# A change to a kernel

A Trainium2 kernel in raw Bass. Each change is traced through the code before it is run; then its result is given, and at the end why.

## The inputs

From the reference program:

~~~python
kernel_name = 'mk_conv_seq_d2_conv_nchw256_r4_748b8f'
~~~

The reference program's inputs, by name, type and shape:

~~~text
x: float32 [4, 64, 32, 32]
L0_conv_W_value: float32 [64, 64]
L0_conv_b_value: float32 [64]
L0_conv_W_off: float32 [64, 64]
L0_conv_b_off: float32 [64]
L0_conv_W_attn: float32 [64, 32]
L0_conv_b_attn: float32 [32]
L0_conv_W_out: float32 [64, 64]
L0_conv_b_out: float32 [64]
L1_conv_move0_bias: float32 [1, 64, 1, 1]
L1_conv_conv_w: float32 [64, 64, 3, 3]
L1_conv_bn_gamma: float32 [64]
L1_conv_bn_beta: float32 [64]
L1_conv_move1_bias: float32 [1, 64, 1, 1]
L1_conv_prelu_a: float32 [64]
L1_conv_move2_bias: float32 [1, 64, 1, 1]
~~~

## The kernel

This version passes the check below. Lines that stand in the diff are not repeated here, as marked.

~~~python
from contextlib import ExitStack
import numpy as np
import concourse.bass as bass
from concourse import mybir
F32 = mybir.dt.float32
BF16 = mybir.dt.bfloat16
I32 = mybir.dt.int32
ALU = mybir.AluOpType
ACT = mybir.ActivationFunctionType
AX = mybir.AxisListType
B, C, H, W = 4, 64, 32, 32
HEADS, POINTS = 8, 4
HD = C // HEADS
HP = HEADS * POINTS
NQ = H * W
PAIR = 2
G = B // PAIR
P = PAIR * C
YH = 2
RH = H // YH
HALF = RH * W
NCH = HALF // P
TAPS = 4
NT = TAPS * TAPS
TAP0 = -2
VP = W + TAPS
# ... lines 27 to 33 stand in the diff
    pos = np.linspace(0.0, 1.0, W) * W - 0.5 - j - second
    sel = np.zeros((P, P), np.float32)
    for g in range(G):
        for i in range(PAIR):
            for h in range(HEADS):
                row = g * C + i * HP + h * POINTS
                sel[row:row + POINTS, i * C + h * HD:i * C + (h + 1) * HD] = 1.0
    eye = np.eye(C)
    avg = np.block([[eye, eye], [eye, eye]]) * 0.5
    diff = np.block([[eye, -eye], [-eye, eye]]) * 0.5
    rows = [pos, j + second, -j, [-(TAP0 + k) for k in range(TAPS)], [0.5, -1.5]]
    rows = np.tile(np.concatenate(rows)[None], (P, 1))
    return np.concatenate([rows, sel, np.eye(P), avg, diff], 1).astype(np.float32)
c_pos, c_abs, c_neg = 0, W, 2 * W
c_tap = 3 * W
c_mid = c_tap + TAPS
c_sel = c_mid + 2
c_eye = c_sel + P
# ... lines 52 to 58 stand in the diff
            return ctx.enter_context(nc.sbuf_tensor(name, shape, dt))
        def sem(name):
# ... lines 61 to 79 stand in the diff
        ex = sb("ex", [P, YH, HALF])
        prob = sb("prob", [P, YH, HALF])
        lmax = sb("lmax", [P, YH, HALF // POINTS])
        lsum = sb("lsum", [P, YH, HALF // POINTS])
        lrec = sb("lrec", [P, YH, HALF // POINTS])
        AR = 4
        a = sb("a", [P, AR, HALF])
        PR = 8
        prod = sb("prod", [P, PR, G, HALF])
        sum2 = sb("sum2", [P, 2, 2, G, HALF])
        sum4 = sb("sum4", [P, 2, G, HALF])
        over = sb("over", [P, 2 * YH])
        overt = sb("overt", [P, 2, HALF])
        overs = sb("overs", [P, 2, HALF])
        flag = sb("flag", [1, 2])
        flagi = sb("flagi", [1, 1], I32)
        x1 = sb("x1", [P, G, NQ])
        sg = sb("sg", [P, G, CP, CP], BF16)
        wabs = sb("wabs", [P, K * K * C])
        bns = sb("bns", [P, G * YH, 6])
        mv = sb("mv", [P, 2])
        st = sb("st", [P, 16])
        spare = prod[:].rearrange("p r g n -> p (r g n)")
        def share(i, n, of=spare):
            return of[:, i * NQ:(i + n) * NQ]
        zz, zr, zq, res = (share(2 * i, 2).rearrange("p (g n) -> p g n", g=G) for i in range(4))
        gxy = share(0, 2).rearrange("p (d n) -> p d n", d=2)
        gt = share(2, 2).rearrange("p (d n) -> p d n", d=2)
        gatt, gay, ga = share(4, 1), share(5, 1), share(6, 1)
# ... lines 109 to 124 stand in the diff
        s_off = sem("offsets_ready")
        s_log = sem("logits_ready")
        s_v = sem("values_ready")
        s_vp = sem("values_stored")
        s_u = sem("positions_ready")
        s_abs = sem("abs_ready")
        s_hat = sem("hats_ready")
        s_exp = sem("exp_ready")
        s_max = sem("max_ready")
        s_sub = sem("sub_ready")
        s_sum = sem("sums_ready")
        s_rec = sem("recips_ready")
        s_prob = sem("probs_ready")
        s_att = sem("probs_turned")
        s_ay = sem("ay_ready")
        s_a = sem("tap_weights_ready")
        s_w = sem("spread_ready")
        s_p = sem("products_ready")
        s_s2 = sem("pair_sums_ready")
        s_s4 = sem("row_sums_ready")
# ... lines 145 to 150 stand in the diff
        s_x1 = sem("x1_ready")
        s_sg = sem("signs_ready")
        s_wc = sem("conv_weights_ready")
        s_wab = sem("abs_weights_ready")
        s_pre = sem("bn_constants")
        s_y = sem("conv_ready")
        s_bns = sem("bn_stats_done")
        s_mv = sem("bn_aggregated")
        s_pair = sem("bn_paired")
        s_st = sem("bn_steps")
        s_sd = sem("bn_root")
        s_k = sem("bn_scale_ready")
        s_z = sem("z_ready")
        s_r = sem("relu_ready")
        s_q = sem("line_ready")
        s_res = sem("result_ready")
        s_done = sem("stored")
        s_ga = sem("g_weights_ready")
        s_gw = sem("g_spread_ready")
        s_gt = sem("g_probs_turned")
        s_gd = sem("g_steps")
        s_gc = sem("g_accumulated")
        s_go = sem("g_projected")
        s_gx = sem("g_x1_ready")
        s_gs = sem("g_signs_ready")
        def chunk(t, g, yh):
            return t[:, g, yh * HALF:(yh + 1) * HALF]
        def rows(ap):
            return ap.rearrange("p (y x) -> p y x", x=W)
        def along(ap, d):
            n = ap.shape[1]
            return ap.unsqueeze(1).to_broadcast([P, RH, n]) if d == 0 else ap.unsqueeze(2).to_broadcast([P, n, W])
        def sel_of(g):
            return cst[g * C:(g + 1) * C, c_sel:c_sel + P]
        def v_window(g, yh, ky, kx):
            y0 = yh * RH + ky + yh
            r = vpad[:, g, y0:y0 + RH, kx:kx + W + 1]
            return bass.AP(r.tensor, r.offset, [r.ap[0], [VP, RH], [W // 2 + 1, 2], [1, W // 2]])
        def by_col_half(ap):
            return ap.rearrange("p (y a x) -> p y a x", a=2, x=W // 2)
# ... lines 191 to 200 stand in the diff
            n = 0
            for yh in range(YH):
                for g in range(G):
                    n += 1
                    sp.wait_ge(s_res, n)
                    dst = out[PAIR * g:PAIR * (g + 1)].rearrange("b c h w -> (b c) (h w)")
                    sp.dma_start(dst[:, yh * HALF:(yh + 1) * HALF], chunk(res, g, yh)).then_inc(s_done, 16)
            sp.wait_ge(s_done, 16 * G * YH)
        @block.tensor
        def _(pe):
            def offsets(yh):
                for d in range(2):
# ... lines 213 to 221 stand in the diff
                        q = yh * HALF + n * P
                        mm = pe.matmul(ps_log[yh][:, at:at + C], xs[:, g, q:q + P], wp[:, 2, :], start=False,
                                       stop=(n == NCH - 1 and g == G - 1), skip_group_check=True)
                mm.then_inc(s_log, 1)
            def turn(yh):
                pe.wait_ge(s_prob, yh + 1)
                for n in range(NCH):
                    mm = pe.transpose(ps_att[yh][:, n * P:(n + 1) * P], prob[:, yh, n * P:(n + 1) * P], cst[:, c_eye:c_eye + P])
                mm.then_inc(s_att, 1)
            def spread(t):
                pe.wait_ge(s_a, t + 1)
                for g in range(G):
                    if t >= 2:
                        pe.wait_ge(s_p, 2 * (t - 2) + g + 1)
                    pe.matmul(ps_w[t % 2][g][:], sel_of(g), a[g * C:(g + 1) * C, t % AR, :], start=True, stop=True).then_inc(s_w, 1)
# ... lines 237 to 281 stand in the diff
                pe.wait_ge(s_x1, 4)
                for n in range(2 * NCH):
                    mm = pe.transpose(bank[n // NCH][:, (n % NCH) * P:(n % NCH + 1) * P],
                                      prob[:, n // NCH, (n % NCH) * P:(n % NCH + 1) * P], cst[:, c_eye:c_eye + P])
                mm.then_inc(s_gt, 1)
                with pe.Fori(0, NQ) as key:
                    pe.wait_ge(s_ga, key + 1)
                    for g in range(G):
                        for yh in range(YH):
                            mm = pe.matmul(bank[4 + 2 * yh + g][:], sel_of(g), ga[g * C:(g + 1) * C, yh * HALF:(yh + 1) * HALF],
                                           start=True, stop=True)
                    mm.then_inc(s_gw, 1)
                pe.wait_ge(s_gc, 1)
                for yh in range(YH):
                    for g in range(G):
                        mm = pe.matmul(ps_out[yh][g][:], wo[:], chunk(gacc, g, yh), start=True, stop=True)
                mm.then_inc(s_go, 1)
# ... lines 299 to 308 stand in the diff
                                       start=(k == 0), stop=(k == K * K - 1))
                    mm.then_inc(s_y, 1)
            pe.wait_ge(s_mv, 1)
            pe.matmul(bank[0][:, 0:2], cst[:, c_avg:c_avg + P], mv[:, 0:2], start=True, stop=True)
            pe.matmul(bank[0][:, 2:3], cst[:, c_dif:c_dif + P], mv[:, 0:1], start=True, stop=True,
# ... lines 314 to 357 stand in the diff
                    act.wait_ge(s_ov, n - 1)
                nc.scalar.activation(overt[:, n % 2, :], u[:, d, yh, :], ACT.Abs, bias=cst[:, c_mid:c_mid + 1]).then_inc(s_ov1, 1)
                act.wait_ge(s_ov1, n + 1)
                nc.scalar.activation(overs[:, n % 2, :], overt[:, n % 2, :], ACT.Relu, bias=cst[:, c_mid + 1:c_mid + 2],
                                     accum_out=over[:, n:n + 1]).then_inc(s_ov, 1)
            act.wait_ge(s_late, 48)
            act.wait_ge(s_zero, 3)
            for i in range(PAIR):
                at = slice(i * C, (i + 1) * C)
                nc.scalar.activation(wcb[at, :, at], wcf[at, :].rearrange("p (k c) -> p k c", k=K * K), ACT.Sign).then_inc(s_wc, 1)
            nc.scalar.activation(wabs[:], wab[:], ACT.Abs, accum_out=st[:, 0:1]).then_inc(s_wab, 1)
            act.wait_ge(s_zero, 4)
            act.wait_ge(s_wab, 1)
            def signs(wait_on, done):
                for n in range(G * YH):
# ... lines 373 to 379 stand in the diff
            with act.If(beyond > 0):
                signs(s_gx, s_gs)
            act.end_ifs()
            nc.scalar.activation(st[:, 14:15], ones[:, 0:1], ACT.Sqrt)
            act.wait_ge(s_st, 3)
            nc.scalar.activation(st[:, 8:9], st[:, 7:8], ACT.Sqrt).then_inc(s_sd, 1)
            act.wait_ge(s_k, 3)
            for n in range(G * YH):
                yh, g = divmod(n, G)
# ... lines 389 to 402 stand in the diff
                    if m >= 2:
                        pool.wait_ge(s_s4, m - 1)
                    pool.tensor_tensor(sum2[:, m % 2, j], prod[:, t % PR], prod[:, (t + 1) % PR], ALU.add).then_inc(s_s2, 1)
                pool.wait_ge(s_s2, 2 * m + 2)
                if m >= 2:
                    pool.wait_ge(s_o, m - 1)
                pool.tensor_tensor(sum4[:, m % 2], sum2[:, m % 2, 0], sum2[:, m % 2, 1], ALU.add).then_inc(s_s4, 1)
        @block.vector
        def _(dve):
            def positions(yh):
                for d in range(2):
# ... lines 414 to 420 stand in the diff
            def spread_points(ap):
                return ap.unsqueeze(2).to_broadcast([P, HALF // POINTS, POINTS])
            def softmax_head(yh):
                dve.wait_ge(s_log, yh + 1)
                nc.vector.tensor_reduce(lmax[:, yh, :], grouped(ps_log[yh][:]), AX.X, ALU.max).then_inc(s_max, 1)
                dve.wait_ge(s_max, yh + 1)
                nc.vector.tensor_tensor(grouped(lsub[:, yh, :]), grouped(ps_log[yh][:]), spread_points(lmax[:, yh, :]),
                                        ALU.subtract).then_inc(s_sub, 1)
            def softmax_tail(yh):
                dve.wait_ge(s_exp, yh + 1)
                nc.vector.tensor_reduce(lsum[:, yh, :], grouped(ex[:, yh, :]), AX.X, ALU.add).then_inc(s_sum, 1)
                dve.wait_ge(s_sum, yh + 1)
                nc.vector.reciprocal(lrec[:, yh, :], lsum[:, yh, :]).then_inc(s_rec, 1)
                dve.wait_ge(s_rec, yh + 1)
                nc.vector.tensor_tensor(grouped(prob[:, yh, :]), grouped(ex[:, yh, :]), spread_points(lrec[:, yh, :]),
                                        ALU.mult).then_inc(s_prob, 1)
            def attend(yh, ky):
                dve.wait_ge(s_att, yh + 1)
                dve.wait_ge(s_hat, (2 if ky == 0 else 5 + ky) if yh == 0 else 13 + ky)
                nc.vector.tensor_tensor(ay[:, yh, ky, :], ps_att[yh][:], hat[:, yh, TAPS + ky, :], ALU.mult).then_inc(s_ay, 1)
            def weight(t):
                yh, k = divmod(t, NT)
                ky, kx = divmod(k, TAPS)
                dve.wait_ge(s_ay, yh * TAPS + ky + 1)
                dve.wait_ge(s_hat, (1 if kx == 0 else 2 + kx) if yh == 0 else 9 + kx)
                if t >= AR:
                    dve.wait_ge(s_w, 2 * (t - AR + 1))
                nc.vector.tensor_tensor(a[:, t % AR, :], ay[:, yh, ky, :], hat[:, yh, kx, :], ALU.mult).then_inc(s_a, 1)
            def product(t):
                yh, k = divmod(t, NT)
                ky, kx = divmod(k, TAPS)
                if t == 0:
                    dve.wait_ge(s_vp, 4)
                if t >= PR:
                    dve.wait_ge(s_s2, (t - PR) // 2 + 1)
                for g in range(G):
# ... lines 457 to 506 stand in the diff
                for yh in range(YH):
                    nc.vector.tensor_copy(gatt[:, yh * HALF:(yh + 1) * HALF], bank[yh][:]).then_inc(s_gd, 1)
                    for d in range(2):
                        at = cst[:, c_abs:c_abs + W] if d == 0 else cst[:, c_abs + yh * RH:c_abs + (yh + 1) * RH]
                        nc.vector.tensor_tensor(rows(gxy[:, d, yh * HALF:(yh + 1) * HALF]), rows(u[:, d, yh, :]), along(at, d),
                                                ALU.add).then_inc(s_gd, 1)
                nc.vector.memset(gacc[:].rearrange("p g n -> p (g n)"), 0.0).then_inc(s_gd, 1)
                def general_hat(axis, key, times, into, base, done):
                    dve.wait_ge(s_gd, base)
                    nc.vector.tensor_scalar(gt[:, 0, :], gxy[:, axis, :], cst[:, bass.ds(c_neg + key, 1)], 1.0, ALU.add,
                                            ALU.add).then_inc(s_gd, 1)
                    dve.wait_ge(s_gd, base + 1)
                    nc.vector.tensor_scalar(gt[:, 1, :], gt[:, 0, :], -1.0, 2.0, ALU.mult, ALU.add).then_inc(s_gd, 1)
                    dve.wait_ge(s_gd, base + 2)
                    nc.vector.tensor_tensor(gt[:, 0, :], gt[:, 0, :], gt[:, 1, :], ALU.min).then_inc(s_gd, 1)
                    dve.wait_ge(s_gd, base + 3)
                    nc.vector.scalar_tensor_tensor(out=into, in0=gt[:, 0, :], scalar=0.0, in1=times, op0=ALU.max,
                                                   op1=ALU.mult).then_inc(done, 1)
                SETUP, PER_Y, PER_X = 7, 4, 3 + G * YH
                with dve.Fori(0, H) as key_y:
                    at_y = SETUP + key_y * (PER_Y + PER_X * W)
                    general_hat(1, key_y, gatt, gay, at_y, s_gd)
                    with dve.Fori(0, W) as key_x:
                        at_x = at_y + PER_Y + PER_X * key_x
                        general_hat(0, key_x, gay, ga, at_x, s_ga)
                        dve.wait_ge(s_gw, W * key_y + key_x + 1)
                        for g in range(G):
                            value = vpad[:, g].rearrange("p y x -> p (y x)")[
                                :, bass.ds(key_y * VP + key_x + (VP + 1) * -TAP0, 1)]
                            for yh in range(YH):
                                nc.vector.scalar_tensor_tensor(out=chunk(gacc, g, yh), in0=bank[4 + 2 * yh + g][:], scalar=value,
                                                               in1=chunk(gacc, g, yh), op0=ALU.mult, op1=ALU.add).then_inc(s_gd, 1)
                dve.wait_ge(s_gd, SETUP + H * (PER_Y + PER_X * W))
                dve.sem_inc(s_gc, 1)
                dve.wait_ge(s_go, 1)
                dve.wait_ge(s_sg, 4)
                for yh in range(YH):
# ... lines 544 to 550 stand in the diff
            nc.vector.bn_aggr(mv[:], bns[:].rearrange("p n s -> p (n s)")).then_inc(s_mv, 1)
            dve.wait_ge(s_pair, 1)
            nc.vector.tensor_copy(st[:, 9:12], bank[0][:, 0:3]).then_inc(s_st, 1)
            dve.wait_ge(s_st, 1)
            dve.wait_ge(s_pre, 5)
            nc.vector.scalar_tensor_tensor(out=st[:, 6:7], in0=st[:, 11:12], scalar=st[:, 11:12], in1=st[:, 10:11], op0=ALU.mult,
                                           op1=ALU.add).then_inc(s_st, 1)
            dve.wait_ge(s_st, 2)
            nc.vector.tensor_scalar(st[:, 7:8], st[:, 6:7], st[:, 2:3], BN_EPS, ALU.mult, ALU.add).then_inc(s_st, 1)
            dve.wait_ge(s_sd, 1)
            nc.vector.reciprocal(st[:, 6:7], st[:, 8:9]).then_inc(s_st, 1)
            dve.wait_ge(s_st, 4)
            nc.vector.scalar_tensor_tensor(out=st[:, 8:9], in0=st[:, 6:7], scalar=st[:, 6:7], in1=st[:, 7:8], op0=ALU.mult,
                                           op1=ALU.mult).then_inc(s_st, 1)
            dve.wait_ge(s_st, 5)
            nc.vector.tensor_scalar(st[:, 11:12], st[:, 8:9], -0.5, 1.5, ALU.mult, ALU.add).then_inc(s_st, 1)
            dve.wait_ge(s_st, 6)
            nc.vector.scalar_tensor_tensor(out=st[:, 10:11], in0=st[:, 11:12], scalar=st[:, 6:7], in1=st[:, 3:4], op0=ALU.mult,
                                           op1=ALU.mult).then_inc(s_k, 1)
            dve.wait_ge(s_k, 1)
# ... lines 571 to 577 stand in the diff
                                               op0=ALU.mult, op1=ALU.add).then_inc(s_z, 1)
            def prelu(n):
                yh, g = divmod(n, G)
                dve.wait_ge(s_r, n + 1)
                dve.wait_ge(s_q, n + 1)
                nc.vector.scalar_tensor_tensor(out=chunk(res, g, yh), in0=chunk(zr, g, yh), scalar=st[:, 5:6], in1=chunk(zq, g, yh),
                                               op0=ALU.mult, op1=ALU.add).then_inc(s_res, 1)
            for n in range(G * YH):
                scaled(n)
                if n >= 2:
                    prelu(n - 2)
            prelu(2)
            prelu(3)
def kernel(**inputs):
    import concourse.bacc as _bacc
    from concourse.bass_utils import run_bass_kernel_spmd as _run
    def get(name):
        return np.ascontiguousarray(inputs[name])
    def blocks(w):
        out = np.zeros((P, w.shape[1] * PAIR), w.dtype)
        for i in range(PAIR):
            out[i * w.shape[0]:(i + 1) * w.shape[0], i * w.shape[1]:(i + 1) * w.shape[1]] = w
        return out
    w_off = get("L0_conv_W_off").reshape(C, HP, 2)
    w_proj = np.stack([blocks(w_off[:, :, 0]), blocks(w_off[:, :, 1]), blocks(get("L0_conv_W_attn"))], 1)
    conv_w = get("L1_conv_conv_w")
    params = [get(n).reshape(C) for n in ("L0_conv_b_value", "L0_conv_b_out", "L1_conv_move0_bias", "L1_conv_bn_gamma",
                                          "L1_conv_bn_beta", "L1_conv_move1_bias", "L1_conv_prelu_a", "L1_conv_move2_bias")]
# ... lines 606 to 617 stand in the diff
    arrays = {n + "_dram": np.ascontiguousarray(v) for n, v in arrays.items()}
    nc = _bacc.Bacc("TRN2", target_bir_lowering=False, num_devices=1)
    args = [nc.dram_tensor(n, v.shape, F32, kind="ExternalInput").ap() for n, v in arrays.items()]
    args.append(nc.dram_tensor("out_dram", (B, C, H, W), F32, kind="ExternalOutput").ap())
    deformable_attention_then_binary_conv(nc, *args)
    r = _run(nc, [arrays], core_ids=[0])
    return r.results[0]["out_dram"]
~~~

## The check

Each version is built for the chip and then run in the instruction-level simulator with its race detector on. The run must end, and the outputs must be finite and agree with the reference within bounds. A version can fail by a data race, a semaphore race, a deadlock, NaN or inf, wrong values, a read of memory that it has not written, or a refusal by the build. The simulator fills memory that was never written with NaN and refuses most reads of bytes that still belong to an earlier tile.

## Change 1, to the kernel above

~~~diff
--- before.py
+++ after.py
@@ -27,7 +27,10 @@
 CP = W + 2
 K = 3
 BN_EPS = 1e-5
-NPRM = 8
+p_bv, p_bo, p_move0, p_gamma, p_beta, p_move1, p_prelu, p_move2 = range(8)
+p_off = 8
+p_att = p_off + 2
+NPRM = p_att + HP
 def constants():
     j = np.arange(W)
     second = (j >= W // 2).astype(np.float64)
@@ -52,7 +55,7 @@
 c_avg = c_eye + P
 c_dif = c_avg + P
 NCONST = c_dif + P
-def deformable_attention_then_binary_conv(nc, x, const, w_proj, w_value, w_out, b_attn, b_off, params, w_conv, w_abs, out):
+def deformable_attention_then_binary_conv(nc, x, const, w_in, w_out, params, w_conv, w_abs, out):
     ctx = ExitStack()
     with ctx:
         def sb(name, shape, dt=F32):
@@ -61,19 +64,18 @@
             return ctx.enter_context(nc.semaphore(name))
         xs = sb("xs", [P, G, NQ])
         cst = sb("cst", [P, NCONST])
-        wp = sb("wp", [P, 3, PAIR * HP])
-        wv = sb("wv", [P, P])
+        win = sb("win", [P, 3 * PAIR * HP + P])
+        wp = win[:, 0:3 * PAIR * HP].rearrange("p (k n) -> p k n", k=3)
+        wv = win[:, 3 * PAIR * HP:]
         wo = sb("wo", [P, P])
-        battn = sb("battn", [1, HP])
         ones = sb("ones", [P, P])
-        boff = sb("boff", [P, 2])
         prm = sb("prm", [P, NPRM])
         wcf = sb("wcf", [P, K * K * C])
         wab = sb("wab", [P, K * K * C])
         wcb = sb("wcb", [P, K * K, P], BF16)
         vpad = sb("vpad", [P, G, VP, VP])
         u = sb("u", [P, 2, YH, HALF])
-        tab = sb("tab", [P, 2, HALF])
+        tab = sb("tab", [P, 3, HALF])
         hat = sb("hat", [P, 2, 2 * TAPS, HALF])
         ay = sb("ay", [P, 2, TAPS, HALF])
         lsub = sb("lsub", [P, YH, HALF])
@@ -109,16 +111,16 @@
         gacc = share(0, 2, sum2[:].rearrange("p m j g n -> p (m j g n)")).rearrange("p (g n) -> p g n", g=G)
         bank = [ctx.enter_context(nc.psum_tensor(f"bank{i}", [P, HALF], F32)) for i in range(8)]
         ps_out = [[bank[0], bank[1]], [bank[2], bank[3]]]
-        ps_w = [[bank[6], bank[7]], [bank[4], bank[5]]]
+        ps_w = [[bank[4], bank[5]], [bank[6], bank[7]]]
         ps_y = [[bank[4], bank[5]], [bank[6], bank[7]]]
         ps_v = [[bank[0], bank[1]], [bank[2], bank[3]]]
         ps_off = [[bank[4], bank[5]], [bank[2], bank[3]]]
-        ps_log = [bank[6], bank[2]]
-        ps_att = [bank[4], bank[3]]
-        s_x = [sem(f"x_in{g}") for g in range(G)]
+        ps_log = [bank[6], bank[7]]
+        ps_att = [bank[0], bank[3]]
+        ps_flag = bank[2]
+        s_x = [sem(f"x_in{yh}") for yh in range(YH)]
         s_cst = sem("const_in")
-        s_wp = sem("proj_in")
-        s_wv = sem("value_w_in")
+        s_win = sem("weights_in")
         s_prm = sem("params_in")
         s_late = sem("late_weights_in")
         s_zero = sem("memsets_done")
@@ -145,6 +147,7 @@
         s_o = sem("projected")
         s_ov1 = sem("over_abs")
         s_ov = sem("over_ready")
+        s_last = sem("last_pair_sums_ready")
         s_fps = sem("flag_summed")
         s_f1 = sem("flag_steps")
         s_flag = sem("flag_ready")
@@ -191,10 +194,12 @@
         block = ctx.enter_context(nc.Block())
         @block.sync
         def _(sp):
-            for g in range(G):
-                sp.dma_start(xs[:, g, :], x[PAIR * g:PAIR * (g + 1)].rearrange("b c h w -> (b c) (h w)")).then_inc(s_x[g], 16)
-            sp.dma_start(wv[:], w_value).then_inc(s_wv, 16)
-            sp.dma_start(prm[:], params).then_inc(s_prm, 16)
+            for yh in range(YH):
+                for g in range(G):
+                    src = x[PAIR * g:PAIR * (g + 1)].rearrange("b c h w -> (b c) (h w)")
+                    sp.dma_start(chunk(xs, g, yh), src[:, yh * HALF:(yh + 1) * HALF]).then_inc(s_x[yh], 16)
+                if yh == 0:
+                    sp.dma_start(cst[:], const).then_inc(s_cst, 16)
             sp.dma_start(wo[:], w_out).then_inc(s_late, 16)
             sp.dma_start(wcf[:], w_conv).then_inc(s_late, 16)
             sp.dma_start(wab[:], w_abs).then_inc(s_late, 16)
@@ -213,9 +218,10 @@
                     for g in range(G):
                         mm = pe.matmul(ps_off[yh][d][g * C:(g + 1) * C, :], wp[:, d, :], chunk(xs, g, yh), start=True, stop=True)
                     mm.then_inc(s_off, 1)
+            def logits_bias(yh):
+                pe.matmul(ps_log[yh][:], ones[0:1, :], prm[0:1, p_att:p_att + HP].unsqueeze(1).to_broadcast([1, HALF // HP, HP]),
+                          start=True, stop=False, skip_group_check=True)
             def logits(yh):
-                pe.matmul(ps_log[yh][:], ones[0:1, :], battn[0:1, :].unsqueeze(1).to_broadcast([1, HALF // HP, HP]),
-                          start=True, stop=False, skip_group_check=True)
                 for n in range(NCH):
                     for g in range(G):
                         at = n * P + g * C
@@ -237,45 +243,57 @@
             def project(m):
                 yh, ky = divmod(m, TAPS)
                 pe.wait_ge(s_s4, m + 1)
-                if yh == 0 and ky == 0:
+                if m == 0:
                     pe.wait_ge(s_late, 48)
+                    pe.wait_ge(s_ay, TAPS)
+                if m == TAPS:
+                    pe.wait_ge(s_ay, 2 * TAPS)
+                    pe.wait_ge(s_f1, 1)
                 for g in range(G):
                     mm = pe.matmul(ps_out[yh][g][:], wo[:], sum4[:, m % 2, g, :], start=(ky == 0), stop=(ky == TAPS - 1))
                 mm.then_inc(s_o, 1)
-            pe.wait_ge(s_wp, 16)
-            pe.wait_ge(s_x[0], 16)
-            pe.wait_ge(s_x[1], 16)
+            def project_last():
+                for j in range(2):
+                    for g in range(G):
+                        pe.wait_ge(s_last, G * j + g + 1)
+                        mm = pe.matmul(ps_out[1][g][:], wo[:], sum2[:, 1, j, g, :], start=False, stop=(j == 1))
+                        if j == 1:
+                            mm.then_inc(s_o, 1)
+            pe.wait_ge(s_zero, 1)
+            for n in range(3):
+                pe.matmul(bank[5][:], ones[:], ones[:].unsqueeze(1).to_broadcast([P, HALF // P, P]), start=True, stop=True)
+            pe.wait_ge(s_prm, 16)
+            logits_bias(0)
+            logits_bias(1)
+            pe.wait_ge(s_win, 16)
+            pe.wait_ge(s_x[0], 32)
+            logits(0)
             offsets(0)
-            pe.wait_ge(s_zero, 1)
-            pe.wait_ge(s_prm, 48)
-            logits(0)
-            pe.wait_ge(s_wv, 16)
+            pe.wait_ge(s_x[1], 32)
             for yh in range(YH):
                 for g in range(G):
-                    pe.matmul(ps_v[yh][g][:], wv[:], chunk(xs, g, yh), start=True, stop=True).then_inc(s_v, 1)
+                    pe.matmul(ps_v[yh][g][:], wv, chunk(xs, g, yh), start=True, stop=True).then_inc(s_v, 1)
+            logits(1)
+            pe.wait_ge(s_cst, 16)
             pe.wait_ge(s_vp, 4)
-            offsets(1)
-            pe.wait_ge(s_cst, 16)
-            pe.wait_ge(s_u, 1)
             turn(0)
             for t in range(NT * YH):
+                if t == 0:
+                    pe.wait_ge(s_u, 2)
                 if t == 1:
-                    pe.wait_ge(s_ay, TAPS)
+                    pe.wait_ge(s_sub, 2)
                 spread(t)
-                if t == 2:
+                if t == 1:
+                    offsets(1)
+                if t == 8:
                     pe.wait_ge(s_u, 4)
-                    logits(1)
-                if t == 9:
                     turn(1)
-                if t == 11:
+                if t == 12:
                     pe.wait_ge(s_ov, 4)
-                    pe.wait_ge(s_sub, 2)
-                    pe.matmul(ps_log[1][0:1, 0:4], ones[:, 0:1], over[:], start=True, stop=True).then_inc(s_fps, 1)
-                if t % TAPS == TAPS - 2 and t > TAPS:
-                    if t // TAPS - 1 == TAPS:
-                        pe.wait_ge(s_ay, 2 * TAPS)
+                    pe.matmul(ps_flag[0:1, 0:4], ones[:, 0:1], over[:], start=True, stop=True).then_inc(s_fps, 1)
+                if t % TAPS == TAPS - 1 and t > TAPS:
                     project(t // TAPS - 1)
-            project(TAPS * YH - 1)
+            project_last()
             pe.wait_ge(s_flag, 1)
             beyond = pe.value_load(flagi[0:1, 0:1], min_val=0, max_val=1)
             with pe.If(beyond > 0):
@@ -299,10 +317,10 @@
                 pe.wait_ge(s_gs, 4)
             pe.end_ifs()
             pe.wait_ge(s_wc, 2)
-            pe.wait_ge(s_sg, 4)
             pe.wait_ge(s_p, 2 * NT * YH)
-            for yh in range(YH):
-                for g in range(G):
+            for g in range(G):
+                pe.wait_ge(s_sg, 3 + g)
+                for yh in range(YH):
                     for k in range(K * K):
                         y0, x0 = yh * RH + k // K, k % K
                         mm = pe.matmul(ps_y[yh][g][:], wcb[:, k, :], sg[:, g, y0:y0 + RH, x0:x0 + W],
@@ -314,44 +332,41 @@
                       skip_group_check=True).then_inc(s_pair, 1)
         @block.scalar
         def _(act):
-            act.dma_start(wp[:], w_proj).then_inc(s_wp, 16)
-            act.dma_start(cst[:], const).then_inc(s_cst, 16)
-            act.dma_start(boff[:], b_off).then_inc(s_prm, 16)
-            act.dma_start(battn[:], b_attn).then_inc(s_prm, 16)
-            done = 0
-            def hats(yh, d, taps):
-                nonlocal done
-                for k in taps:
-                    place = done % 2
-                    if done >= 2:
-                        act.wait_ge(s_hat, done - 1)
-                    nc.scalar.activation(tab[:, place, :], u[:, d, yh, :], ACT.Abs,
-                                         bias=cst[:, c_tap + k:c_tap + k + 1]).then_inc(s_abs, 1)
-                    done += 1
-                    act.wait_ge(s_abs, done)
-                    nc.scalar.activation(hat[:, yh, d * TAPS + k, :], tab[:, place, :], ACT.Relu, bias=1.0, scale=-1.0).then_inc(s_hat, 1)
-            act.wait_ge(s_cst, 16)
-            act.wait_ge(s_u, 1)
-            hats(0, 0, [0])
-            act.wait_ge(s_u, 2)
-            hats(0, 1, [0])
+            act.dma_start(win[:], w_in).then_inc(s_win, 16)
+            act.dma_start(prm[:], params).then_inc(s_prm, 16)
+            order = [(0, 0, 0), (0, 1, 0), (0, 0, 1), (0, 0, 2), (0, 0, 3), (0, 1, 1), (0, 1, 2), (0, 1, 3)]
+            order += [(1, d, k) for d in range(2) for k in range(TAPS)]
+            def distance(n):
+                if n == len(order):
+                    return
+                yh, d, k = order[n]
+                act.wait_ge(s_u, 2 * yh + d + 1)
+                if n >= 3:
+                    act.wait_ge(s_hat, n - 2)
+                nc.scalar.activation(tab[:, n % 3, :], u[:, d, yh, :], ACT.Abs, bias=cst[:, c_tap + k:c_tap + k + 1]).then_inc(s_abs, 1)
+            def hats(first, last):
+                for n in range(first, last):
+                    distance(n + 1)
+                    yh, d, k = order[n]
+                    act.wait_ge(s_abs, n + 1)
+                    nc.scalar.activation(hat[:, yh, d * TAPS + k, :], tab[:, n % 3, :], ACT.Relu, bias=1.0, scale=-1.0).then_inc(s_hat, 1)
             act.wait_ge(s_sub, 1)
             nc.scalar.activation(ex[:, 0, :], lsub[:, 0, :], ACT.Exp).then_inc(s_exp, 1)
-            act.wait_ge(s_prm, 48)
+            act.wait_ge(s_cst, 16)
+            distance(0)
+            hats(0, 2)
+            act.wait_ge(s_prm, 16)
             act.wait_ge(s_zero, 2)
             for n in range(G * YH):
                 yh, g = divmod(n, G)
                 act.wait_ge(s_v, n + 1)
                 y0 = yh * RH - TAP0
                 nc.scalar.activation(vpad[:, g, y0:y0 + RH, -TAP0:W - TAP0], rows(ps_v[yh][g][:]), ACT.Identity,
-                                     bias=prm[:, 0:1]).then_inc(s_vp, 1)
-            hats(0, 0, [1, 2, 3])
-            hats(0, 1, [1, 2, 3])
-            act.wait_ge(s_u, 4)
-            hats(1, 0, range(TAPS))
-            hats(1, 1, range(TAPS))
+                                     bias=prm[:, p_bv:p_bv + 1]).then_inc(s_vp, 1)
+            hats(2, 7)
             act.wait_ge(s_sub, 2)
             nc.scalar.activation(ex[:, 1, :], lsub[:, 1, :], ACT.Exp).then_inc(s_exp, 1)
+            hats(7, 16)
             for n in range(2 * YH):
                 yh, d = divmod(n, 2)
                 if n >= 2:
@@ -373,7 +388,7 @@
                     yh, g = divmod(n, G)
                     act.wait_ge(wait_on, n + 1)
                     nc.scalar.activation(sg[:, g, 1 + yh * RH:1 + (yh + 1) * RH, 1:1 + W], rows(chunk(x1, g, yh)), ACT.Sign,
-                                         bias=prm[:, 2:3]).then_inc(done, 1)
+                                         bias=prm[:, p_move0:p_move0 + 1]).then_inc(done, 1)
             signs(s_x1, s_sg)
             act.wait_ge(s_flag, 1)
             beyond = act.value_load(flagi[0:1, 0:1], min_val=0, max_val=1)
@@ -389,14 +404,14 @@
                 act.wait_ge(s_z, n + 1)
                 nc.scalar.activation(chunk(zr, g, yh), chunk(zz, g, yh), ACT.Relu, bias=st[:, 12:13]).then_inc(s_r, 1)
                 nc.scalar.activation(chunk(zq, g, yh), chunk(zz, g, yh), ACT.Identity, bias=st[:, 13:14],
-                                     scale=prm[:, 6:7]).then_inc(s_q, 1)
+                                     scale=prm[:, p_prelu:p_prelu + 1]).then_inc(s_q, 1)
         @block.gpsimd
         def _(pool):
             pool.memset(ones[:], 1.0).then_inc(s_zero, 1)
             pool.memset(vpad[:].rearrange("p g y x -> p (g y x)"), 0.0).then_inc(s_zero, 1)
             pool.memset(wcb[:].rearrange("p k c -> p (k c)"), 0.0).then_inc(s_zero, 1)
             pool.memset(sg[:].rearrange("p g y x -> p (g y x)"), 0.0).then_inc(s_zero, 1)
-            for m in range(TAPS * YH):
+            for m in range(TAPS * YH - 1):
                 for j in range(2):
                     t = TAPS * m + 2 * j
                     pool.wait_ge(s_p, 2 * (t + 2))
@@ -414,7 +429,7 @@
                     n = 2 * yh + d
                     dve.wait_ge(s_off, n + 1)
                     at = cst[:, c_pos:c_pos + W] if d == 0 else cst[:, c_pos + yh * RH:c_pos + (yh + 1) * RH]
-                    nc.vector.scalar_tensor_tensor(out=rows(u[:, d, yh, :]), in0=rows(ps_off[yh][d][:]), scalar=boff[:, d:d + 1],
+                    nc.vector.scalar_tensor_tensor(out=rows(u[:, d, yh, :]), in0=rows(ps_off[yh][d][:]), scalar=prm[:, p_off + d:p_off + d + 1],
                                                    in1=along(at, d), op0=ALU.add, op1=ALU.add).then_inc(s_u, 1)
             def grouped(ap):
                 return ap.rearrange("p (n k) -> p n k", k=POINTS)
@@ -457,50 +472,64 @@
                     dve.wait_ge(s_w, 2 * t + g + 1)
                     nc.vector.tensor_tensor(by_col_half(prod[:, t % PR, g, :]), by_col_half(ps_w[t % 2][g][:]),
                                             v_window(g, yh, ky, kx), ALU.mult).then_inc(s_p, 1)
+            def residual_of(yh, g, done):
+                nc.vector.scalar_tensor_tensor(out=chunk(x1, g, yh), in0=ps_out[yh][g][:], scalar=prm[:, p_bo:p_bo + 1],
+                                               in1=chunk(xs, g, yh), op0=ALU.add, op1=ALU.add).then_inc(done, 1)
             def residual(yh, done):
                 for g in range(G):
-                    nc.vector.scalar_tensor_tensor(out=chunk(x1, g, yh), in0=ps_out[yh][g][:], scalar=prm[:, 1:2],
-                                                   in1=chunk(xs, g, yh), op0=ALU.add, op1=ALU.add).then_inc(done, 1)
+                    residual_of(yh, g, done)
+            def last_pair(j):
+                m = TAPS * YH - 1
+                dve.wait_ge(s_s4, m - 1)
+                for g in range(G):
+                    t = TAPS * m + 2 * j
+                    dve.wait_ge(s_p, 2 * (t + 1) + g + 1)
+                    nc.vector.tensor_tensor(sum2[:, 1, j, g, :], prod[:, t % PR, g, :], prod[:, (t + 1) % PR, g, :],
+                                            ALU.add).then_inc(s_last, 1)
+            softmax_head(0)
             dve.wait_ge(s_cst, 16)
-            dve.wait_ge(s_prm, 48)
+            dve.wait_ge(s_prm, 16)
             positions(0)
-            softmax_head(0)
             softmax_tail(0)
-            positions(1)
+            softmax_head(1)
             attend(0, 0)
             weight(0)
             weight(1)
             for ky in range(1, TAPS):
                 attend(0, ky)
             for t in range(NT * YH):
+                if t == 2:
+                    positions(1)
                 if t == 5:
-                    softmax_head(1)
-                if t == 8:
                     softmax_tail(1)
-                if 11 <= t < 11 + TAPS:
-                    attend(1, t - 11)
-                if t == 13:
+                if 10 <= t < 10 + TAPS:
+                    attend(1, t - 10)
+                if t == 14:
                     dve.wait_ge(s_fps, 1)
-                    nc.vector.reduce_sum(flag[:, 0:1], ps_log[1][0:1, 0:4], AX.X).then_inc(s_f1, 1)
-                if t == 15:
+                    nc.vector.reduce_sum(flag[:, 0:1], ps_flag[0:1, 0:4], AX.X).then_inc(s_f1, 1)
+                if t == 16:
                     dve.wait_ge(s_f1, 1)
                     nc.vector.tensor_scalar(flagi[:], flag[:, 0:1], 0.0, None, ALU.is_gt).then_inc(s_flag, 1)
-                if t == 16:
+                if t == 18:
                     dve.wait_ge(s_wab, 1)
                     nc.vector.tensor_scalar(st[:, 1:2], st[:, 0:1], 1.0 / (K * K * C), None, ALU.mult).then_inc(s_pre, 1)
-                    nc.vector.tensor_tensor(st[:, 4:5], prm[:, 4:5], prm[:, 5:6], ALU.add).then_inc(s_pre, 1)
-                    nc.vector.tensor_scalar(st[:, 5:6], prm[:, 6:7], -1.0, 1.0, ALU.mult, ALU.add).then_inc(s_pre, 1)
+                    nc.vector.tensor_tensor(st[:, 4:5], prm[:, p_beta:p_beta + 1], prm[:, p_move1:p_move1 + 1], ALU.add).then_inc(s_pre, 1)
+                    nc.vector.tensor_scalar(st[:, 5:6], prm[:, p_prelu:p_prelu + 1], -1.0, 1.0, ALU.mult, ALU.add).then_inc(s_pre, 1)
                     dve.wait_ge(s_pre, 3)
                     nc.vector.tensor_tensor(st[:, 2:3], st[:, 1:2], st[:, 1:2], ALU.mult).then_inc(s_pre, 1)
-                    nc.vector.tensor_tensor(st[:, 3:4], st[:, 1:2], prm[:, 3:4], ALU.mult).then_inc(s_pre, 1)
+                    nc.vector.tensor_tensor(st[:, 3:4], st[:, 1:2], prm[:, p_gamma:p_gamma + 1], ALU.mult).then_inc(s_pre, 1)
                 if t + 2 < NT * YH:
                     weight(t + 2)
                 product(t)
-                if t == NT + 6:
+                if t == NT + 8:
                     dve.wait_ge(s_o, TAPS)
                     residual(0, s_x1)
-            dve.wait_ge(s_o, TAPS * YH)
-            residual(1, s_x1)
+                if t == NT * YH - 2:
+                    last_pair(0)
+            last_pair(1)
+            for g in range(G):
+                dve.wait_ge(s_o, TAPS * YH - 1 + g + 1)
+                residual_of(1, g, s_x1)
             beyond = dve.value_load(flagi[0:1, 0:1], min_val=0, max_val=1)
             with dve.If(beyond > 0):
                 dve.wait_ge(s_gt, 1)
@@ -544,7 +573,7 @@
                     residual(yh, s_gx)
             dve.end_ifs()
             for n in range(G * YH):
-                yh, g = divmod(n, G)
+                g, yh = divmod(n, YH)
                 dve.wait_ge(s_y, n + 1)
                 nc.vector.bn_stats(bns[:, n, :], ps_y[yh][g][:]).then_inc(s_bns, 1)
             dve.wait_ge(s_bns, G * YH)
@@ -571,7 +600,7 @@
             nc.vector.scalar_tensor_tensor(out=st[:, 12:13], in0=st[:, 9:10], scalar=st[:, 10:11], in1=st[:, 4:5], op0=ALU.mult,
                                            op1=ALU.subtract, reverse1=True).then_inc(s_k, 1)
             dve.wait_ge(s_k, 2)
-            nc.vector.tensor_scalar(st[:, 13:14], st[:, 12:13], prm[:, 6:7], prm[:, 7:8], ALU.mult, ALU.add).then_inc(s_k, 1)
+            nc.vector.tensor_scalar(st[:, 13:14], st[:, 12:13], prm[:, p_prelu:p_prelu + 1], prm[:, p_move2:p_move2 + 1], ALU.mult, ALU.add).then_inc(s_k, 1)
             def scaled(n):
                 yh, g = divmod(n, G)
                 nc.vector.scalar_tensor_tensor(out=chunk(zz, g, yh), in0=ps_y[yh][g][:], scalar=st[:, 10:11], in1=chunk(x1, g, yh),
@@ -606,12 +635,10 @@
     arrays = {
         "x": get("x"),
         "const": constants(),
-        "w_proj": w_proj,
-        "w_value": blocks(get("L0_conv_W_value")),
+        "w_in": np.concatenate([w_proj.reshape(P, -1), blocks(get("L0_conv_W_value"))], 1),
         "w_out": blocks(get("L0_conv_W_out")),
-        "b_attn": get("L0_conv_b_attn").reshape(1, HP),
-        "b_off": np.tile(get("L0_conv_b_off").reshape(HP, 2), (B, 1)),
-        "params": np.tile(np.stack(params, 1), (PAIR, 1)),
+        "params": np.concatenate([np.tile(np.stack(params, 1), (PAIR, 1)), np.tile(get("L0_conv_b_off").reshape(HP, 2), (B, 1)),
+                                  np.tile(get("L0_conv_b_attn").reshape(1, HP), (P, 1))], 1),
         "w_conv": np.tile(conv_w.transpose(1, 2, 3, 0).reshape(C, K * K * C), (PAIR, 1)),
         "w_abs": np.tile(conv_w.reshape(C, C * K * K), (PAIR, 1)),
     }
~~~

### Trace

**Step 1, the hunks in order.**
- Constants: column names `p_bv` to `p_move2`, `p_off` = 8, `p_att` = 10, `NPRM` = 42.
- Signature and buffers: `win` holds `wp` and `wv`; `battn` and `boff` go; `tab` gets three slots.
- Banks: `ps_w` pairs swap, `ps_log` = 6, 7, `ps_att` = 0, 3, `ps_flag` = 2. Semaphores: `s_x` per row half, `s_win`, `s_last`.
- Sync: x in four half loads, `cst` between them.
- PE: warm-up matmuls on bank 5, bias matmuls split off, `project_last`, new schedule, conv with g outermost.
- ACT: `win` and `prm` loads, `order`, `distance`, `hats(first, last)`, exp moved.
- Pool: `m` stops at 6.
- DVE: `softmax_head(0)` first, `softmax_head(1)` before the taps, `positions(1)` at t == 2, `last_pair`, `residual_of`, bn index order.
- Host: packed `w_in` and `params`.

**Step 2, packing and space.** `win` is 3·64 + 128 = 320 columns; `w_proj.reshape(P, -1)` gives 192 and the value blocks 128. `params` is 8 + 2 + 32 = 42 columns, equal to `NPRM`. The bias row `prm[0:1, 10:42]` is one partition and matches `ones[0:1, :]` as a K = 1 operand. SBUF adds 2048 bytes in `tab`; the printed shapes add up to about 198,300 bytes against roughly 208 KiB usable. No trouble there.

**Step 3, input waits.** Each `s_x[yh]` receives two DMAs of 16, and PE waits for 32, the full sum, so both have landed. `s_win`, `s_prm` and `s_cst` have one DMA each and waits of 16. PE reads `ones` after `s_zero` 1. Closed.

**Step 4, bank reuse before the tap loop.** Are banks free when rewritten?
- Warm-up, then `ps_off[0][1]`, write bank 5: both PE, in order, with no reader of the first.
- Bank 6 gets bias(0) and `logits(0)`; bank 7 gets bias(1), then `logits(1)`.
- The values go to banks 0 to 3; `pe.wait_ge(s_vp, 4)` covers their ACT reads before `turn(0)` writes bank 0.
- `spread(0)` writes banks 4, 5 after `s_u` 2, which covers the reads of `ps_off[0]`.
- `spread(1)` writes banks 6, 7 after `s_sub` 2, which covers both softmax heads.

Closed by those waits.

**Step 5, ACT's new pipeline, first trips.** Entries of `order`: 0 (0,0,0), 1 (0,1,0), 2 to 4 (0,0,1..3), 5 to 7 (0,1,1..3), 8 (1,0,0). `hats` does, for each n, `distance(n + 1)` and then the Relu that increments `s_hat`.
- `distance(0)` waits `s_u` 1.
- `hats(0, 2)`: n = 0 issues `distance(1)` (`s_u` 2) and makes `s_hat` 1. n = 1 issues `distance(2)` (`s_u` 1) and makes `s_hat` 2.
- The four `vpad` writes follow.
- `hats(2, 7)`: n = 2 to 6 issue distances 3 to 7, all with yh = 0, needing at most `s_u` 2. `s_hat` reaches 7.

Slot reuse: `distance(3)` overwrites slot 0 after `s_hat` 1, which entry 0's Relu gave. Correct.

**Step 6, does the look-ahead cross a half too early?** After `hats(2, 7)` ACT waits `s_sub` 2 and issues exp 1. `hats(7, 16)` starts with n = 7, whose first action is `distance(8)`. `order[8]` has yh = 1, d = 0, so `act.wait_ge(s_u, 2 * yh + d + 1)` is a wait for `s_u` 3. Only after that wait does ACT reach the Relu of entry 7, the eighth `s_hat` increment.

Who raises `s_u` to 3? `positions(0)` raises it to 2. The third comes from `positions(1)`, now on DVE inside the tap loop under `if t == 2:`.

**Step 7, what DVE needs before t == 2.** The new DVE order is `softmax_head(0)`, `positions(0)`, `softmax_tail(0)`, `softmax_head(1)`, `attend(0, 0)`, `weight(0)`, `weight(1)`, then

`for ky in range(1, TAPS): attend(0, ky)`

and only then the tap loop. `attend` is unchanged: `dve.wait_ge(s_hat, (2 if ky == 0 else 5 + ky) if yh == 0 else 13 + ky)`.
- ky = 0 waits 2: met.
- `weight(1)` has kx = 1 and waits 3: met.
- ky = 1 waits 6, ky = 2 waits 7: met by `hats(2, 7)`.
- ky = 3 waits 8: this is the Relu of entry 7.

So DVE waits at `attend(0, 3)` for `s_hat` 8; ACT waits in `distance(8)` for `s_u` 3; that increment lies behind DVE's wait in DVE's own program. Could another instruction supply either? The only `s_hat` increment is in `hats`, and the only `s_u` increment is in `positions`. The cycle closes whatever the timing.

**Step 8, do the other engines reach this point?** `softmax_head(1)` needs `logits(1)`, which PE issues before `turn(0)` after values with no blocked wait. `turn(0)` needs `s_prob` 1, from `softmax_tail(0)`, and exp 0 needs only `s_sub` 1. DVE thus gets to `attend(0, 3)`. PE issues `spread(0)` and `spread(1)`, since `s_a` 2 is reached, then `offsets(1)`, then stops at `spread(2)` waiting for `s_a` 3. Pool waits for `s_p` 4. Nothing breaks the cycle.

**Step 9, remaining places, briefly.**
- `offsets(1)` writes banks 2, 3, whose value reads ended by `s_vp` 4. `turn(1)` on bank 3 and the flag on bank 2 follow `s_u` 4.
- `project(0)` on bank 0 waits `s_ay` 4; `project(4)` on banks 2, 3 waits `s_ay` 8 and `s_f1` 1.
- `last_pair`: `s_s4` 6 means m = 5 has finished reading `sum2[:, 1]`. At t = 30, j = 0 needs products 28 and 29, `s_p` 59 + g, already issued.
- `s_o`: seven from `project`, then 8 and 9 from `project_last`; DVE waits 8 + g.
- Conv: `s_sg` 3 + g covers both halves of g, since signs are made in the order (0,0), (0,1), (1,0), (1,1); `bn_stats` follows with `g, yh = divmod(n, YH)`.

None of these faults, and none is reached before the stop except the bank handovers of step 4.

**Step 10, weighing.** The bank, count and packing suspicions closed. The one fault is the one-ahead `distance(n + 1)` placed before the Relu of n = 7: it makes the last yh = 0 hat depend on `positions(1)`, which DVE issues only after consuming that hat. It is certain on every schedule, and no race or refusal was found ahead of it. The forecast is a deadlock between ACT and DVE.

Verdict before the run: it deadlocks (chance of passing: 3 in 100).

### Result

The version deadlocked.

~~~text
DeadlockException: Deadlock detected!
simulate(): machine quiescent with 12 timeline(s) still parked — deadlock:
  Core 0: DVE waits for ACT, ACT waits for DVE.
  The program has branches, so an instruction said to be still to come may never run.
  Core 0: DVE is stuck at I-666 (TensorTensor, kernel.py:455): hats_ready (Sem113) is 7 and must be >= 8. ACT I-459 (Activation, kernel.py:352) would add 1, but comes 2 instructions after I-456, where ACT is stuck; 8 more instructions would add to it.
  Core 0: ACT is stuck at I-456 (EventSemaphore, just before kernel.py:346): positions_ready (Sem111) is 2 and must be >= 3. DVE I-683 (TensorScalarPtr, kernel.py:432) would add 1, but comes 10 instructions after I-666, where DVE is stuck; 1 more instruction would add to it.
  Core 0: PL is stuck at I-571 (TensorTensor, kernel.py:420): products_ready (Sem124) is 0 and must be 
~~~

## Trying a fix

Steps 6 and 7 found this: the message's `hats_ready` 7 of 8 is DVE in `attend(0, 3)`, and `positions_ready` 2 of 3 is ACT in `distance(8)`. A repair must issue the eighth Relu before that wait, keeping the look-ahead inside each half.

~~~diff
--- before.py
+++ after.py
@@ -347,8 +347,11 @@
             def hats(first, last):
                 for n in range(first, last):
-                    distance(n + 1)
+                    if n + 1 != 2 * TAPS:
+                        distance(n + 1)
                     yh, d, k = order[n]
                     act.wait_ge(s_abs, n + 1)
                     nc.scalar.activation(hat[:, yh, d * TAPS + k, :], tab[:, n % 3, :], ACT.Relu, bias=1.0, scale=-1.0).then_inc(s_hat, 1)
+                    if n + 1 == 2 * TAPS:
+                        distance(n + 1)
             act.wait_ge(s_sub, 1)
             nc.scalar.activation(ex[:, 0, :], lsub[:, 0, :], ACT.Exp).then_inc(s_exp, 1)
~~~

Entry 7's Relu now needs only its own `s_abs` 8, so `s_hat` reaches 8, DVE enters the tap loop and `positions(1)` raises `s_u` to 4. `distance(8)` still precedes Relu 8, and its slot wait, `s_hat` 6, is met. No buffer or count changes. The later schedule, the flag, `last_pair` and the convolution, has not yet run; the counts recounted there agree, so a hidden fault is the remaining risk. Chance of passing: 87 in 100.

The patched version passed the check.

The pass confirms the cycle and the later schedule in the simulator; the patched version was not run on a chip. It cures the fault, giving up one look-ahead, entry 8's Abs before entry 7's Relu. "must issue the eighth Relu before that wait" is too strong: `positions(1)` could instead precede `attend(0, 3)`. "needs only its own `s_abs` 8" omits `act.wait_ge(s_sub, 2)`, which `softmax_head(1)` meets.

## Why change 1 failed

ACT and DVE each run their own program in order, so a wait placed early for a later entry holds back every increment behind it. This rests on the code's waits. Before the change, `hats` had no look-ahead and `act.wait_ge(s_u, 4)` followed all of the first half's hats; DVE also ran `positions(1)` before `attend(0, 0)`. The Trainium skill's "Debugging Trainium Hangs" names unsatisfiable waits as a cause, so a chip would hang as well (not run).

The trace in hindsight. The trace's forecast of a deadlock was right, and steps 6 and 7 decided it.

Step 9 is false where it says "none is reached before the stop except the bank handovers of step 4". It lists `offsets(1)` on banks 2 and 3 itself, and PE issues that at t == 1, before stopping at `spread(2)`, as step 8 says.

The failing run settles the cycle. The patched version's pass bears on the later handovers of step 9, which the failing run never reached.

To carry over. When a software pipeline on one engine starts the next entry's work early, check at each group boundary what that entry waits for, and whether the supplier first needs the result still held behind the look-ahead.
